# A change to a kernel

A Trainium2 kernel in raw Bass. Each change is traced through the code before it is run; then its result is given, and at the end why.

## The inputs

The reference program's inputs, by name, type and shape:

~~~text
x: float32 [3125, 256]
src: int32 [50000]
dst: int32 [50000]
L0_gnn_weight: float32 [256, 256]
L0_gnn_attn_l: float32 [4, 64]
L0_gnn_attn_r: float32 [4, 64]
L0_ffn_attention_mask: float32 [8, 1, 1, 128]
L0_ffn_wr: float32 [256, 1]
L0_ffn_br: float32 [1]
L0_ffn_w1: float32 [256, 1024]
L0_ffn_b1: float32 [1024]
L0_ffn_w2: float32 [1024, 256]
L0_ffn_b2: float32 [256]
L1_gnn_W: float32 [256, 256]
L1_gnn_b: float32 [256]
L1_ffn_W_fx: float32 [256, 512]
L1_ffn_b_fx: float32 [512]
L1_ffn_W_x: float32 [256, 512]
L1_ffn_b_x: float32 [512]
L1_ffn_W_slice: float32 [64, 64]
L1_ffn_b_slice: float32 [64]
L1_ffn_W_q: float32 [64, 64]
L1_ffn_W_k: float32 [64, 64]
L1_ffn_W_v: float32 [64, 64]
L1_ffn_W_out: float32 [512, 256]
L1_ffn_b_out: float32 [256]
L1_ffn_temperature: float32 [1, 8, 1, 1]
L2_gnn_W: float32 [256, 256]
L2_gnn_b: float32 [256]
L2_ffn_router_w: float32 [8, 256]
L2_ffn_w1: float32 [8, 256, 256]
L2_ffn_b1: float32 [8, 256]
L2_ffn_w2: float32 [8, 256, 256]
L2_ffn_b2: float32 [8, 256]
L3_gnn_W: float32 [256, 8, 32]
L3_gnn_att_src: float32 [8, 32]
L3_gnn_att_dst: float32 [8, 32]
L3_gnn_bias: float32 [256]
L3_ffn_Wr: float32 [256, 8]
L3_ffn_br: float32 [8]
L3_ffn_W1: float32 [8, 256, 512]
L3_ffn_b1: float32 [8, 512]
L3_ffn_W2: float32 [8, 512, 256]
L3_ffn_b2: float32 [8, 256]
L3_ffn_gamma: float32 [256]
L3_ffn_beta: float32 [256]
~~~

## The kernel

This version passes the check below. Parts that the changes do not touch are left out, as marked.

~~~python
import concourse.bass as bass
from concourse import mybir
from contextlib import ExitStack
F32 = mybir.dt.float32
I32 = mybir.dt.int32
BF16 = mybir.dt.bfloat16
ALU = mybir.AluOpType
ACT = mybir.ActivationFunctionType
AX = mybir.AxisListType
ds = bass.ds
P = 128
D = 256
KB = D // P
N_NODES = 3125
N_EDGES = 50000
NT = (N_NODES + P - 1) // P
REST = N_NODES - (NT - 1) * P
CH = 5
NC = NT // CH
CW = CH * P
HALF = CW // 2
ROW = 264
ET = 392
SLOTS = 416
# ... lines 25 to 31 stand in the diff
ORDER = ("g0", "f0", "g1", "t1", "g2", "m2", "g3", "f3", "n3")
GNNS = ("g0", "g1", "g2", "g3")
BIG_NUM = 3.0e38
# ... lines 35 to 40 stand in the diff
    def __init__(self, sem):
        self.sem, self.done, self.turn = sem, 0, 0
    def mark(self, ins):
        ins.then_inc(self.sem, 1)
        self.done += 1
    def sync(self, eng):
        eng.wait_ge(self.sem, self.turn + self.done)
    def step(self, eng, ins):
        self.mark(ins)
        self.sync(eng)
# ... lines 51 to 55 left out
def build(nc, a, out):
    ctx = ExitStack()
    with ctx:
        def sb(name, shape, dt=F32):
            return ctx.enter_context(nc.sbuf_tensor(name, shape, dt))
        sems = {}
        def sem(name):
            if name not in sems:
                sems[name] = ctx.enter_context(nc.semaphore(name))
            return sems[name]
        X = sb("X", [P, NT * D])
        ACC = sb("ACC", [P, NT * ROW])
        BIG = sb("BIG", [P, 12800])
        XS = sb("XS", [P, CH * D])
# ... lines 70 to 72 left out
        WG = sb("WG", [P, KB * 272])
        SW = sb("SW", [P, CH * 512])
# ... lines 75 to 82 stand in the diff
        IOTAB = sb("IOTAB", [P, P], BF16)
        ZEROB = sb("ZEROB", [P, NT], BF16)
# ... lines 85 to 95 left out
        DINV = sb("DINV", [P, NT])
        DEG = sb("DEG", [P, NT])
        SMALL = sb("SMALL", [P, 6 * 200])
        IDN = sb("IDN", [P, 2 * NT], I32)
        SLI = sb("SLI", [P, 4], I32)
        SLF = sb("SLF", [P, 16])
        TMP = sb("TMP", [P, 2 * ROW])
        COEF = sb("COEF", [P, NT])
        CSTB = sb("CSTB", [P, 13 * D])
        B1 = sb("B1", [P, 16])
        PB = [ctx.enter_context(nc.psum_tensor(f"PB{i}", [P, 512], F32)) for i in range(8)]
# ... lines 107 to 112 stand in the diff
        dst2 = SW[:, 0:ET].bitcast(I32)
        dlo = SW[:, ET:2 * ET].bitcast(I32)
        dhi = SW[:, 2 * ET:3 * ET].bitcast(I32)
        dlob = SW[:, 3 * ET:3 * ET + ET // 2].bitcast(BF16)
        dhib = SW[:, 4 * ET:4 * ET + ET // 2].bitcast(BF16)
        HB = 7
        H_TURNS = ET // (2 * HB)
        H_EARLY = 8
        ob = OH[:, 0:HB * P].bitcast(BF16)
        oa = TMP[:, 0:HB * NT].bitcast(BF16)
        slot_src = SW[:, 0:512].bitcast(I32)
        slot_dst = SW[:, 512:1024].bitcast(I32)
        slot_srcf = SW[:, 1024:1536]
        slot_dstf = SW[:, 1536:2048]
# ... lines 127 to 137 left out
        BOUTB = CSTB[:, 11 * D:12 * D]
        LBIAS = CSTB[:, 9 * D:11 * D]
        SWT = BIG[:, :]
        VW, MO, MM = ACC[0:64, 0:2048], ACC[0:64, 2048:3072], ACC[:, 4096:5120]
        TOKT = XS[:, 0:1024]
        WSUM = SMALL[:, 200:712]
        NORM, RN, RNB, KT, VT = SW[0:1, 0:512], SW[0:1, 512:1024], SW[0:64, 512:1024], SW[0:64, 1024:1536], SW[0:64, 1536:2048]
        TOK, QT, ATT, ATTT = XT[0:64, 0:512], XT[0:64, 512:1024], SW[0:64, 0:512], SW[0:64, 2048:2560]
        ROUTER = CSTB[:, 12 * D:12 * D + 16]
        B2D = ACC[0:8 * CH, 0:CH * D]
        COMBW = SMALL[:, 960:960 + P]
        COMB = COMBW[:, 0:8 * CH]
# ... lines 150 to 156 stand in the diff
        def chunks(eng, body):
            with eng.Fori(0, NC - 1) as c:
                body(c, True)
            body(NC - 1, False)
# ... lines 161 to 163 left out
            return (c + 1, j + k - CH) if more else None
        block = ctx.enter_context(nc.Block())
# ... lines 166 to 178 stand in the diff
            sp.dma_start(CSTB[:, D:2 * D], a["L0_gnn_attn_r"].rearrange("h d -> (h d)").partition_broadcast(P)).then_inc(sem("ld_w0"), 16)
            def store_table(st):
                for c in range(NC):
                    sp.wait_ge(sem("rows"), rows_before(st) + AHEAD + (c + 1) * CH)
                    sp.dma_start(table[c * CW:(c + 1) * CW, :].rearrange("(t p) c -> p t c", p=P),
                                 ACC[:, c * CH * ROW:(c + 1) * CH * ROW].rearrange("p (t c) -> p t c", c=ROW)).then_inc(sem("table_stored"), 16)
                    sp.wait_ge(sem("table_stored"), (GNNS.index(st) * NC + c + 1) * 16)
# ... lines 186 to 190 left out
            sp.dma_start(CSTB[:, 2 * D:3 * D], a["L0_ffn_b2"].partition_broadcast(P)).then_inc(sem("ld_f0"), 16)
            sp.dma_start(CSTB[:, 3 * D:4 * D], a["L0_ffn_wr"].rearrange("a b -> (a b)").partition_broadcast(P)).then_inc(sem("ld_f0"), 16)
            sp.dma_start(SLF[:, 15:16], a["L0_ffn_br"].partition_broadcast(P)).then_inc(sem("ld_f0"), 16)
# ... lines 194 to 196 left out
            sp.dma_start(RANKROW, wtab.rearrange("a b -> (a b)").partition_broadcast(P)).then_inc(sem("f0_rankrow"), 16)
# ... lines 198 to 204 stand in the diff
            sp.dma_start(WA[0:64, 2048:4096].rearrange("p (h c) -> p h c", h=8), a["L1_ffn_W_xT"].rearrange("(h p) c -> p h c", p=64)).then_inc(sem("ld_t1"), 16)
# ... lines 206 to 210 left out
            sp.dma_start(BOUTB, a["L1_ffn_b_out"].partition_broadcast(P)).then_inc(sem("ld_t1"), 16)
            sp.dma_start(BFX, a["L1_ffn_b_fx"].rearrange("(a n) -> a n", a=1)).then_inc(sem("ld_t1"), 16)
            sp.dma_start(TEMPC, a["L1_ffn_temperature"].rearrange("a h b c -> (a h b c)").partition_broadcast(P)).then_inc(sem("ld_t1"), 16)
            sp.dma_start(BSL, a["L1_ffn_b_slice"].partition_broadcast(P)).then_inc(sem("ld_t1"), 16)
# ... lines 215 to 221 stand in the diff
            sp.dma_start(WB[:, :].rearrange("p (e b c) -> p e b c", e=8, b=KB), a["L2_ffn_w2"].rearrange("e (b p) c -> p e b c", p=P)).then_inc(sem("ld_m2"), 16)
# ... lines 223 to 225 left out
            sp.wait_ge(sem("m2_b2zero"), 1)
# ... lines 227 to 235 stand in the diff
            sp.wait_ge(sem("f3_chosen"), 1)
            e = [sp.value_load(CHOSEN[0:1, k:k + 1], min_val=0, max_val=7) for k in range(2)]
            one = lambda name, k: a[name][ds(e[k], 1)]
# ... lines 239 to 243 left out
            for k in range(2):
                sp.dma_start(WB[:, k * 1024:(k + 1) * 1024].rearrange("p (b c) -> p b c", b=4),
                             one("L3_ffn_W2", k).rearrange("e (b p) c -> p (e b) c", p=P)).then_inc(sem("ld_f3b"), 16)
                sp.dma_start(CSTB[:, k * D:(k + 1) * D], one("L3_ffn_b2", k).rearrange("e c -> (e c)").partition_broadcast(P)).then_inc(sem("ld_f3b"), 16)
# ... lines 248 to 252 left out
            sp.dma_start(out[(NT - 1) * P:N_NODES, :], X[0:REST, (NT - 1) * D:NT * D]).then_inc(sem("stored"), 16)
            sp.wait_ge(sem("stored"), (NC + 1) * 16)
        @block.gpsimd
        def _(g):
# ... lines 257 to 266 left out
            g.wait_ge(sem("table_stored"), 16 * NC)
            g.wait_ge(sem("ld_idn"), 32)
            for t in range(NT):
                g.indirect_dma_start(out=BIG[:, t * ROW:(t + 1) * ROW], out_offset=None, in_=table,
                                     in_offset=bass.IndirectOffsetOnAxis(ap=IDN[:, t:t + 1], axis=0)).then_inc(sem("g0_gathered"), 16)
                g.indirect_dma_start(out=ACC[:, t * ROW:(t + 1) * ROW], out_offset=None, in_=table,
                                     in_offset=bass.IndirectOffsetOnAxis(ap=IDN[:, NT + t:NT + t + 1], axis=0)).then_inc(sem("g0_gathered"), 16)
            g.wait_ge(sem("slot_tile"), 1)
            for k in range(4):
                g.indirect_dma_start(out=slot_src[:, k * P:(k + 1) * P], out_offset=None, in_=a["src"].rearrange("(t e) -> t e", e=P),
                                     in_offset=bass.IndirectOffsetOnAxis(ap=SLI[:, k:k + 1], axis=0)).then_inc(sem("ld_slots"), 16)
                g.indirect_dma_start(out=slot_dst[:, k * P:(k + 1) * P], out_offset=None, in_=a["dst"].rearrange("(t e) -> t e", e=P),
                                     in_offset=bass.IndirectOffsetOnAxis(ap=SLI[:, k:k + 1], axis=0)).then_inc(sem("ld_slots"), 16)
            def gather_slots(tb, st):
                g.wait_ge(sem("table_stored"), (GNNS.index(tb) + 1) * NC * 16)
                g.wait_ge(sem("slots_ready"), 1)
                g.tensor_copy(IDX[:, 0:GRP], SRCI[:, 0:GRP]).then_inc(sem(f"{st}_ix"), 1)
                with g.Fori(0, TURNS) as i:
                    for q in range(NG):
                        n = i * BODY + q * GRP
                        r = (q + 1) % NG
                        g.wait_ge(sem(f"{st}_mm"), BODY + n - 2 * GRP)
                        g.wait_ge(sem(f"{st}_ix"), i * NG + q + 1)
                        g.tensor_copy(IDX[:, r * GRP:(r + 1) * GRP], SRCI[:, ds(n + GRP, GRP)]).then_inc(sem(f"{st}_ix"), 1)
                        for k in range(q * GRP, (q + 1) * GRP):
# ... lines 292 to 298 stand in the diff
                for j in range(CH):
                    n = c * CH + j
# ... lines 301 to 307 stand in the diff
                                     in_offset=bass.IndirectOffsetOnAxis(ap=IDX[:, k:k + 1], axis=0)).then_inc(sem("a3_in0"), 16)
            with g.Fori(0, NC) as c:
                g.wait_ge(sem("a3_out"), c + 1)
                acc = ACC[:, ds(c * CH * ROW, CH * ROW)].rearrange("p (t c) -> p t c", c=ROW)[:, :, 0:D]
                g.tensor_tensor(acc, acc, CSTB[:, 6 * D:7 * D].unsqueeze(1).to_broadcast([P, CH, D]), ALU.add).then_inc(sem("a3_biased"), 1)
        @block.tensor
        def _(pe):
            pe.sem_inc(sem("tp"), AHEAD)
            pe.wait_ge(sem("cst"), 6)
            def turn(st, c, j):
# ... lines 318 to 320 left out
                for b in range(KB):
                    mm = pe.transpose(PB[j % 2][:, b * P:(b + 1) * P], XS[:, j * D + b * P:j * D + (b + 1) * P], IDENT[:, :])
                mm.then_inc(sem("tp"), 1)
            def project(st, width):
                pe.sem_inc(sem(f"{st}_mm"), AHEAD)
                def body(c, more):
                    for j in range(CH):
                        at = ahead(c, j, 2, more)
                        if at:
                            turn(st, *at)
                        n = c * CH + j
                        pe.wait_ge(sem("xt"), tiles_before(st) + AHEAD + n + 1)
                        pe.wait_ge(sem("rows"), rows_before(st) + AHEAD + n + 1 - CH)
                        for b in range(KB):
                            mm = pe.matmul(PB[2 + j][:, 0:width], XT[:, b * CW + j * P:b * CW + (j + 1) * P],
                                           WG[:, b * GW:b * GW + width], start=(b == 0), stop=(b == KB - 1))
                        mm.then_inc(sem(f"{st}_mm"), 1)
# ... lines 338 to 354 left out
            project("g0", ROW)
# ... lines 356 to 360 left out
            for k in range(4):
# ... lines 362 to 367 stand in the diff
                def body(c, more):
                    pe.wait_ge(sem("xt"), tiles_before(st) + AHEAD + c * CH + CH)
                    pe.wait_ge(*ready1)
                    for h in range(8):
                        n = c * 8 + h
                        pe.wait_ge(sem(f"{st}_act"), AHEAD + n + 1 - 2)
                        for s in range(2):
                            for b in range(KB):
                                mm = pe.matmul(PB[2 + 2 * (h % 2) + s][:, 0:HALF], w1[:, b * 1024 + h * P:b * 1024 + (h + 1) * P],
                                               XT[:, b * CW + s * HALF:b * CW + (s + 1) * HALF], start=(b == 0), stop=(b == KB - 1))
                        mm.then_inc(sem(f"{st}_hid"), 1)
                    if more:
                        for j in range(CH):
                            turn(st, c + 1, j)
                    pe.wait_ge(sem(f"{st}_act"), AHEAD + c * 8 + 8)
                    pe.wait_ge(*ready2)
                    for j in range(CH):
                        n = c * CH + j
                        pe.wait_ge(sem(f"{st}_out"), AHEAD + n + 1 - (1 if j == 0 else 2))
                        for h in range(8):
                            mm = pe.matmul(PB[6 + j % 2][:, 0:D], HT[:, h * CW + j * P:h * CW + (j + 1) * P], w2[:, h * D:(h + 1) * D],
                                           start=(h == 0), stop=(h == 7))
                        mm.then_inc(sem(f"{st}_y"), 1)
                for j in range(CH):
                    turn(st, 0, j)
                chunks(pe, body)
            pe.wait_ge(sem("f0_score"), 1)
            pe.transpose(PB[2][0:NT, 0:P], COEF[:, :], IDENT[:, :]).then_inc(sem("f0_scoreP"), 1)
            pe.wait_ge(sem("ld_f0"), 16 * 6)
            pe.wait_ge(sem("f0_scoreT"), 1)
# ... lines 398 to 413 stand in the diff
                pe.wait_ge(sem("ld_t1"), 16 * 12)
                pe.wait_ge(sem("a1_acc"), BODY + SLOTS)
# ... lines 416 to 445 left out
                def body(c, more):
                    for j in range(CH):
                        for k, part in ((2, lambda cc, jj: turn(st, cc, jj)), (1, logits)):
                            at = ahead(c, j, k, more)
                            if at:
                                part(*at)
                        tokens(c, j)
# ... lines 453 to 480 left out
                for h in range(8):
                    o = slice(h * 64, h * 64 + 64)
                    mm = pe.transpose(PB[6][0:64, o], ATT[:, o], IDENT[0:64, 0:64])
# ... lines 484 to 490 left out
                for n in range(NT):
                    if n > 1:
                        pe.wait_ge(sem(f"{st}_out"), n - 1)
                    for b in range(4):
                        mm = pe.matmul(PB[4 + n % 2][:, 0:D], SWT[:, b * NT * P + n * P:b * NT * P + (n + 1) * P], MM[:, b * D:(b + 1) * D],
# ... lines 496 to 502 stand in the diff
                pe.sem_inc(sem(f"{st}_hid"), AHEAD)
# ... lines 504 to 512 left out
                def body(c, more):
# ... lines 514 to 538 left out
                    pe.transpose(PB[2][:, 0:P], COMBW, IDENT[:, :]).then_inc(sem(f"{st}_combT"), 1)
# ... lines 540 to 546 left out
                chunks(pe, body)
            pe.wait_ge(sem("ld_m2"), 16 * 9)
            experts("m2")
            def sum_attended(st):
                regs = [pe.alloc_register(f"{st}_win{k}") for k in range(GRP)]
                def turned(g, r, first):
                    pe.wait_ge(sem(f"{st}_oh"), g + 1)
                    for s in range(2):
                        if not first:
                            pe.wait_ge(sem(f"{st}_tpc"), 2 * g + s - 1)
                        for k in range(4):
                            o = (r * GRP + s * 4 + k) * P
                            mm = pe.transpose(PB[4 + s][:, k * P:(k + 1) * P], OH4[:, o:o + P], IDENT[:, :])
                        mm.then_inc(sem(f"{st}_turned"), 1)
# ... lines 561 to 567 stand in the diff
                                       AD.rearrange("p (a n) -> p a n", a=2)[:, :, ds(w, 8)], start=True, stop=True)
                    mm.then_inc(sem(f"{st}_ad"), 1)
                pe.sem_inc(sem(f"{st}_mm"), BODY)
# ... lines 571 to 574 left out
                with pe.Fori(0, TURNS) as i:
                    for q in range(NG):
                        g = i * NG + q
                        terms(g + 1, q + 1, (g + 1) * GRP)
                        pe.wait_ge(sem(f"{st}_scaled"), g + 1)
                        for k in range(GRP):
                            if k == 4:
                                turned(g + 2, (q + 2) % NG, False)
                            n = i * BODY + q * GRP + k
                            pe.wait_ge(sem(f"{st}_acc"), BODY + n + 1 - 4)
                            pe.matmul(PB[k % 4][:, 0:ROW], OH4[:, (q * GRP + k) * P:(q * GRP + k + 1) * P],
                                      G[:, (q * GRP + k) * ROW:(q * GRP + k + 1) * ROW], start=True, stop=True).then_inc(sem(f"{st}_mm"), 1)
# ... lines 587 to 594 stand in the diff
            mean = PB[0][0:1, 0:D]
            for t in range(NT):
                pe.matmul(mean, RSTD[:, t:t + 1], X[:, t * D:(t + 1) * D], start=(t == 0), stop=False)
# ... lines 598 to 608 stand in the diff
            mm.then_inc(sem("f3_logits"), 1)
            ffn("f3", WA, WB, (sem("ld_f3a"), 16 * 4), (sem("f3_weights"), 1))
        @block.scalar
        def _(act):
            act.sem_inc(sem("xt"), AHEAD)
            def ln_root(st):
                act.wait_ge(sem("var"), ORDER.index(st) + 1)
# ... lines 616 to 620 left out
            def project(st):
                with act.Fori(0, NC) as c:
                    for j in range(CH):
                        act.wait_ge(sem(f"{st}_mm"), AHEAD + c * CH + j + 1 - CH)
                        to_xt(st, c, j)
            def relus(st):
                act.wait_ge(sem(f"{st}_acc"), BODY + SLOTS)
                with act.Fori(0, NT) as t:
                    act.activation(BIG[:, ds(t * D, D)], ACC[:, ds(t * ROW, D)], ACT.Relu, scale=DINV[:, ds(t, 1)]).then_inc(sem(f"{st}_relu"), 1)
            def ffn(st, func, root=None):
                act.sem_inc(sem(f"{st}_act"), AHEAD)
                def body(c, more, first=False):
                    for h in range(8):
                        act.wait_ge(sem(f"{st}_hid"), AHEAD + c * 8 + h + 1)
                        k = 2 + 2 * (h % 2)
                        for s in range(2):
                            ins = act.activation(HT[:, h * CW + s * HALF:h * CW + (s + 1) * HALF], PB[k + s][:, 0:HALF], func, bias=B1[:, h:h + 1])
                        ins.then_inc(sem(f"{st}_act"), 1)
                        if h == 1 and root and not first:
                            root(c - 1)
                    if more:
                        for j in range(CH):
                            to_xt(st, c + 1, j)
# ... lines 644 to 664 left out
            def slices(st):
# ... lines 666 to 673 left out
                def body(c, more):
                    for j in range(CH):
                        for k, part in ((2, turned), (1, exps)):
                            at = ahead(c, j, k, more)
                            if at:
                                part(*at)
                        to_swt(st, c * CH + j)
# ... lines 681 to 699 left out
            def body(c, more):
                act.wait_ge(sem(f"{st}_sub"), c + 1)
                act.activation(COMB, COMB, ACT.Exp).then_inc(sem(f"{st}_exp"), 1)
                for h in range(16):
                    act.wait_ge(sem(f"{st}_hid"), AHEAD + c * 16 + h + 1)
                    for s in range(2):
                        ins = act.activation(HT[:, (h % 4) * CW + s * HALF:(h % 4) * CW + (s + 1) * HALF], PB[2 + 2 * (h % 2) + s][:, 0:HALF],
                                             ACT.Gelu, bias=B1[:, h:h + 1])
                    ins.then_inc(sem(f"{st}_act"), 1)
                if more:
                    for j in range(CH):
                        to_xt(st, c + 1, j)
# ... lines 712 to 729 left out
            with act.Fori(0, TURNS) as i:
                for q in range(NG):
                    g = i * NG + q
                    copy_turned(g + 2, q % 2)
                    exps(g + 1, (q + 1) % NG)
# ... lines 735 to 741 left out
            def root(c):
                act.wait_ge(sem("var"), ORDER.index("n3") + c + 1)
# ... lines 744 to 747 left out
        def _(v):
# ... lines 749 to 754 stand in the diff
            v.tensor_copy(IOTAB[:, :], IOTA[:, :]).then_inc(sem("iotab"), 1)
            v.wait_ge(sem("ld_dst"), 16)
            line.mark(v.tensor_scalar(dlo, dst2, P - 1, None, ALU.bitwise_and))
            line.step(v, v.tensor_scalar(dhi, dst2, 7, None, ALU.arith_shift_right))
            line.mark(v.tensor_copy(dlob, dlo))
            line.step(v, v.tensor_copy(dhib, dhi))
            v.wait_ge(sem("iotab"), 1)
            def count(first, turns):
                with v.Fori(0, turns) as i:
                    for r in range(2):
                        v.wait_ge(sem("h_used"), (first + i) * 2 + r + 1)
                        at = (first + i) * 2 * HB + r * HB
                        v.tensor_tensor(ob[:, r * HB * P:(r + 1) * HB * P].rearrange("p (k n) -> p k n", k=HB),
                                        IOTAB[:, :].unsqueeze(1).to_broadcast([P, HB, P]),
                                        dlob[:, ds(at, HB)].unsqueeze(2).to_broadcast([P, HB, P]), ALU.is_equal)
# ... lines 770 to 783 left out
            def moments(st):
# ... lines 785 to 794 left out
                v.wait_ge(sem("std"), ORDER.index(st) + 1)
# ... lines 796 to 813 left out
            v.wait_ge(sem("x_padded"), 1)
# ... lines 815 to 818 left out
            def project(st, width, scaled):
                def body(c, more):
                    for j in range(CH):
                        at = ahead(c, j, 3, more)
                        if at:
                            ln_apply(st, *at, False)
                        t = c * CH + j
                        v.wait_ge(sem(f"{st}_mm"), AHEAD + t + 1)
                        if scaled:
                            ins = v.tensor_scalar(tile(ACC, t, width, ROW), PB[2 + j][:, 0:width], DINV[:, ds(t, 1)], None, ALU.mult)
                        else:
                            ins = v.tensor_copy(tile(ACC, t, min(width, ROW), ROW), PB[2 + j][:, 0:min(width, ROW)])
                            if width > ROW:
                                ins = v.tensor_copy(AD[:, ds(t * 8, 8)], PB[2 + j][:, ROW:width])
                        ins.then_inc(sem("rows"), 1)
# ... lines 834 to 846 left out
            line.step(v, v.tensor_copy(SMALL[:, 64:64 + NT].bitcast(I32), SMALL[:, 32:32 + NT]))
            line.step(v, v.tensor_scalar(SMALL[:, 96:96 + NT].bitcast(I32), SMALL[:, 64:64 + NT].bitcast(I32), 7, None, ALU.arith_shift_right))
            line.step(v, v.tensor_copy(SMALL[:, 128:128 + NT], SMALL[:, 96:96 + NT].bitcast(I32)))
# ... lines 850 to 853 left out
            line.step(v, v.tensor_reduce(SLF[:, 0:4], le, AX.X, ALU.add))
# ... lines 855 to 860 stand in the diff
            line.mark(v.tensor_copy(slot_srcf, slot_src))
            line.step(v, v.tensor_copy(slot_dstf, slot_dst))
# ... lines 863 to 871 stand in the diff
            v.wait_ge(sem("slots_ready"), 1)
            v.wait_ge(sem("g0_gathered"), 16 * 2 * NT)
            heads = lambda buf: buf.rearrange("p (t c) -> p t c", c=ROW)
            al = ADS[:, 0:4 * NT].rearrange("p (t h) -> p t h", h=4)
            z2 = SMALL[:, 200:200 + 4 * NT].rearrange("p (t h) -> p t h", h=4)
            line.step(v, v.tensor_tensor(al, heads(ACC[:, :])[:, :, D:D + 4], heads(BIG[:, 0:NT * ROW])[:, :, D + 4:D + 8], ALU.add))
# ... lines 878 to 933 left out
            for c in range(NC):
# ... lines 935 to 940 left out
                for j in range(CH):
                    t = c * CH + j
                    v.wait_ge(sem("f0_y"), t + 1)
                    v.tensor_tensor(TMP[:, (j % 2) * D:(j % 2 + 1) * D], PB[6 + j % 2][:, 0:D], CSTB[:, 2 * D:3 * D], ALU.add).then_inc(sem("f0_out"), 1)
# ... lines 945 to 947 left out
            def sum_slots(st, width):
                v.sem_inc(sem(f"{st}_acc"), BODY)
                def onehot(half, first):
                    v.tensor_tensor(OH[:, half * GRP * P:(half + 1) * GRP * P].rearrange("p (k n) -> p k n", k=GRP),
                                    IOTA[:, :].unsqueeze(1).to_broadcast([P, GRP, P]),
# ... lines 953 to 961 stand in the diff
                        for k in range(GRP):
                            row = v.snap(regs[k], min_val=0, max_val=(NT - 1) * ROW)
                            v.wait_ge(sem(f"{st}_mm"), BODY + n0 + k + 1)
# ... lines 965 to 970 stand in the diff
            def gcn(st, sums, bias):
                moments(st)
                project(st, D, True)
                v.wait_ge(sem("table_stored"), (GNNS.index(st) + 1) * NC * 16)
# ... lines 975 to 977 left out
                with v.Fori(0, NC) as c:
                    line.enter(c, CH)
                    for j in range(CH):
                        t = c * CH + j
                        line.mark(v.scalar_tensor_tensor(tile(ACC, t, D, ROW), bias, T1[:, ds(t, 1)], tile(ACC, t, D, ROW), ALU.mult, ALU.add))
# ... lines 983 to 1022 left out
            def normalise(c, j):
# ... lines 1024 to 1029 left out
                v.tensor_scalar(sm, sm, MASK[:, ds(n, 1)], None, ALU.mult).then_inc(sem(f"{st}_rs"), 1)
                v.wait_ge(sem(f"{st}_rs"), n + 1)
                v.tensor_tensor(g8(w), g8(w), sm.unsqueeze(2).to_broadcast([P, 8, 64]), ALU.mult).then_inc(sem(f"{st}_sw"), 1)
            def body(c, more):
                for j in range(CH):
                    at = ahead(c, j, 3, more)
                    if at:
                        apply(*at)
                    normalise(c, j)
                    at = ahead(c, j, 1, more)
                    if at:
                        shift(*at)
# ... lines 1042 to 1078 left out
            for k in range(4):
                line.mark(v.tensor_copy(MM[0:64, k * D:(k + 1) * D], PB[k][0:64, 0:D]))
                ins = v.tensor_copy(MO[:, k * D:(k + 1) * D], PB[k][0:64, D:2 * D])
            ins.then_inc(sem(f"{st}_mout"), 1)
# ... lines 1083 to 1119 left out
            def body(c, more):
# ... lines 1121 to 1152 left out
                for k in range(3):
                    w = min(512, CH * D - k * 512)
                    xx = X[:, ds(c * CH * D + k * 512, w)]
                    ins = v.tensor_tensor(xx, xx, PB[3 + k][:, 0:w], ALU.add)
                ins.then_inc(sem(f"{st}_b2"), 1)
                v.wait_ge(sem(f"{st}_b2"), AHEAD + c + 1)
                chunk_stats(c)
            with v.Fori(0, NC - 1) as c:
                line.enter(c, per)
                body(c, True)
            line.leave(NC - 1, per)
# ... lines 1164 to 1182 stand in the diff
            line.step(v, v.tensor_tensor(h8(bound), h8(a_dst), UM.unsqueeze(1).to_broadcast([P, NT, 8]), ALU.add))
            line.step(v, v.tensor_scalar(slope, bound, 0.2, None, ALU.mult))
            v.tensor_tensor(bound, bound, slope, ALU.max).then_inc(sem(f"{st}_ad"), 1)
            v.wait_ge(sem("table_stored"), (GNNS.index(st) + 1) * NC * 16)
            line.step(v, v.memset(ACC[:, :], 0.0))
            st = "a3"
            v.sem_inc(sem(f"{st}_acc"), BODY)
            r8 = lambda buf: buf.rearrange("p (k h) -> p k h", h=8)
            def onehot(r, first):
                v.tensor_tensor(OH4[:, r * GRP * P:(r + 1) * GRP * P].rearrange("p (k n) -> p k n", k=GRP),
                                IOTA[:, :].unsqueeze(1).to_broadcast([P, GRP, P]),
                                DREL[:, ds(first, GRP)].unsqueeze(2).to_broadcast([P, GRP, P]), ALU.is_equal).then_inc(sem(f"{st}_oh"), 1)
            def logits(g, r, gathered):
                v.wait_ge(sem(f"{st}_in{r}"), gathered)
# ... lines 1197 to 1204 left out
            def scale(g, r, first, count):
                if first == 0:
                    v.wait_ge(sem(f"{st}_exp"), g + 1)
                for k in range(first, first + count):
                    row = G[:, (r * GRP + k) * ROW:(r * GRP + k + 1) * ROW]
                    chans = row[:, 0:D].rearrange("p (h d) -> p h d", h=8)
                    ins = v.tensor_tensor(chans, chans, row[:, D:D + 8].unsqueeze(2).to_broadcast([P, 8, 32]), ALU.mult)
                if first + count == GRP:
                    ins.then_inc(sem(f"{st}_scaled"), 1)
# ... lines 1214 to 1217 left out
            regs = [v.alloc_register(f"{st}_row{k}") for k in range(GRP)]
            per = 3
            with v.Fori(0, TURNS) as i:
                line.enter(i, per * NG)
                for q in range(NG):
                    g = i * NG + q
                    n0 = i * BODY + q * GRP
                    v.wait_ge(sem(f"{st}_mm"), BODY + n0)
                    onehot((q + 3) % NG, n0 + 3 * GRP)
                    v.load(regs, WROW[0:1, ds(n0, GRP)])
                    for k in range(GRP):
# ... lines 1229 to 1233 left out
                        v.wait_ge(sem(f"{st}_mm"), BODY + n0 + k + 1)
                        v.wait_ge(sem(f"{st}_acc"), BODY + n0 + k)
                        dst = ACC[:, ds(row, ROW)]
                        v.tensor_tensor(dst, dst, PB[k % 4][:, 0:ROW], ALU.add).then_inc(sem(f"{st}_acc"), 1)
            line.leave(TURNS, per * NG)
            v.wait_ge(sem(f"{st}_acc"), BODY + SLOTS)
# ... lines 1240 to 1248 left out
            def body(c, more):
                if more:
                    scaled_sums(c + 1)
                v.wait_ge(sem("a3_biased"), c + 1)
                line.step(v, v.scalar_tensor_tensor(chunk(X, c), chunk(ACC, c, D, ROW), 0.0, chunk(X, c), ALU.max, ALU.add))
                chunk_stats(c)
            scaled_sums(0)
            with v.Fori(0, NC - 1) as c:
                line.enter(c, 1)
                body(c, True)
            line.leave(NC - 1, 1)
            body(NC - 1, False)
            st = "f3"
            moments(st)
# ... lines 1263 to 1273 stand in the diff
            def softmax8(n):
# ... lines 1275 to 1282 left out
            line.step(v, v.tensor_scalar(P2, R, float(N_NODES), None, ALU.mult))
# ... lines 1284 to 1307 left out
            v.scalar_tensor_tensor(CSTB[:, 0:D], CSTB[:, D:2 * D], SMALL[:, 51:52], CSTB[:, 0:D], ALU.mult, ALU.add).then_inc(sem(f"{st}_weights"), 1)
# ... lines 1309 to 1322 left out
            def finish(c):
                v.wait_ge(sem("std"), ORDER.index("n3") + c + 1)
# ... lines 1325 to 1334 left out
            def body(c, first, more):
                v.wait_ge(sem("xs"), tiles_before(st) + c * CH + CH)
                for j in range(CH):
                    line.mark(v.tensor_tensor(tile(ACC, c * CH + j, D, ROW), XS[:, j * D:(j + 1) * D], CSTB[:, 0:D], ALU.add))
                line.sync(v)
                if more:
                    for j in range(CH):
                        ln_apply(st, c + 1, j, False)
                if not first:
                    finish(c - 1)
                for j in range(CH):
                    t = c * CH + j
                    o = tile(ACC, t, D, ROW)
                    v.wait_ge(sem(f"{st}_y"), t + 1)
                    v.tensor_tensor(o, PB[6 + j % 2][:, 0:D], o, ALU.add).then_inc(sem(f"{st}_out"), 1)
                    v.wait_ge(sem(f"{st}_out"), AHEAD + t + 1)
                    v.bn_stats(tile(ST6, t, 6, 6), o).then_inc(sem("bn"), 1)
                out_moments(c)
# ... lines 1353 to 1381 left out
~~~

## The check

Each version is built for the chip and then run in the instruction-level simulator with its race detector on. The run must end, and the outputs must be finite and agree with the reference within bounds. A version can fail by a data race, a semaphore race, a deadlock, NaN or inf, wrong values, a read of memory that it has not written, or a refusal by the build. The simulator fills memory that was never written with NaN and refuses most reads of bytes that still belong to an earlier tile. The race detector takes semaphore waits and drains, with what follows from them, as order. Queue order serves between TensorE's matmuls and transposes, except in the row-tile case below; on another engine it does not order a compute instruction's write after an earlier compute instruction's read, whatever the distance. It also counts as data races, when nothing orders them, two engines on one PSUM bank and 32-partition quadrant, reads included; two matmuls from different row tiles of one tiling mode into one bank and quadrant; and two Pool instructions in which different Q7 cores both read or both write the same 16 partitions, the cores being counted from each operand's start partition. A wait on an engine's compute instruction covers its earlier compute instructions. Most reads of SBUF or PSUM bytes last written under another tensor's name are refused, padding included.

## Change 1, to the kernel above

~~~diff
--- before.py
+++ after.py
@@ -25,7 +25,11 @@
 GRP = 8
 NG = 4
 BODY = GRP * NG
+TG = 6
+RING = TG * GRP
 TURNS = SLOTS // BODY
+T_GROUPS = ET // GRP
+S_GROUPS = SLOTS // GRP
 LN_EPS = 1e-5
 KSEL = 1561
 CAP3 = float(-(-N_NODES * 5 // 4 // 8))
@@ -35,6 +39,8 @@
 AHEAD = 5
 def tiles_before(st):
     return NT * ORDER.index(st)
+def groups_at(q):
+    return (T_GROUPS - q + TG - 1) // TG
 def rows_before(st):
     return NT * GNNS.index(st)
 class Chain:
@@ -75,8 +81,9 @@
         OH = sb("OH", [P, 2 * GRP * P])
         SRCI = sb("SRCI", [P, SLOTS + GRP * NG], I32)
         DREL = sb("DREL", [P, SLOTS + GRP * NG])
-        IDX = sb("IDX", [P, NG * GRP], I32)
+        IDX = sb("IDX", [P, TG * GRP], I32)
         WROW = sb("WROW", [1, 512], I32)
+        TROW = sb("TROW", [1, 512], I32)
         IDENT = sb("IDENT", [P, P])
         ONES = sb("ONES", [P, P])
         IOTA = sb("IOTA", [P, P])
@@ -107,6 +114,10 @@
         table = nc.dram_tensor("table", (NT * P, ROW), F32, kind="Internal").ap()
         wtab = nc.dram_tensor("wtab", (1, NT * P), F32, kind="Internal").ap()
         G = BIG[:, 0:BODY * ROW]
+        GT = BIG[:, 0:RING * ROW]
+        TSRC = CSTB[:, 0:ET + GRP].bitcast(I32)
+        tile_src = SW[:, 2048:2560].bitcast(I32)
+        tile_srcf = SW[:, 0:512]
         RANKROW = BIG[:, 5120:5120 + NT * P]
         JUNK = BIG[:, 5120 + NT * P:5120 + 2 * NT * P]
         HT = BIG[:, 0:8 * CW]
@@ -150,7 +161,7 @@
         COMBT = SMALL[0:8 * CH, 800:800 + P]
         AD = SMALL[:, 0:16 * NT]
         OH4, OHT = WA, WB
-        WHEAD = sb("WHEAD", [1, 512], I32)
+        WHEAD = XS[0:1, 0:512].bitcast(I32)
         WR, BR = CSTB[:, 12 * D + 16:12 * D + 32], CSTB[:, 12 * D + 32:12 * D + 40]
         CHOSEN = sb("CHOSEN", [1, 2], I32)
         dvec = Chain(sem("dve_line"))
@@ -166,13 +177,15 @@
         @block.sync
         def _(sp):
             sp.dma_start(dst2, a["dst"].rearrange("(p c) -> p c", p=P)).then_inc(sem("ld_dst"), 16)
-            sp.wait_ge(sem("x_padded"), 1)
+            sp.wait_ge(sem("x_padded"), 2)
             sp.dma_start(X[:, 0:(NT - 1) * D].rearrange("p (t c) -> p t c", c=D),
                          a["x"][0:(NT - 1) * P, :].rearrange("(t p) c -> p t c", p=P)).then_inc(sem("ld_x"), 16)
             sp.dma_start(X[0:REST, (NT - 1) * D:NT * D], a["x"][(NT - 1) * P:N_NODES, :]).then_inc(sem("ld_x"), 16)
             with nc.allow_non_contiguous_dma(reason="edge index columns"):
                 sp.dma_start(IDN[:, 0:NT], a["dst"][0:NT * P].rearrange("(t p) -> p t", p=P)).then_inc(sem("ld_idn"), 16)
                 sp.dma_start(IDN[:, NT:2 * NT], a["src"][0:NT * P].rearrange("(t p) -> p t", p=P)).then_inc(sem("ld_idn"), 16)
+            sp.dma_start(tile_src[:, 0:3 * P].rearrange("p (k e) -> p k e", k=3), a["src"][0:3 * P * P].rearrange("(k p e) -> p k e", k=3, p=P)).then_inc(sem("ld_tsrc"), 16)
+            sp.dma_start(tile_src[0:ET - 3 * P, 3 * P:4 * P], a["src"][3 * P * P:ET * P].rearrange("(p e) -> p e", e=P)).then_inc(sem("ld_tsrc"), 16)
             wg = WG[:, :].rearrange("p (b c) -> p b c", b=KB)
             sp.dma_start(wg[:, :, 0:D], a["L0_gnn_weight"].rearrange("(b p) c -> p b c", p=P)).then_inc(sem("ld_w0"), 16)
             sp.dma_start(CSTB[:, 0:D], a["L0_gnn_attn_l"].rearrange("h d -> (h d)").partition_broadcast(P)).then_inc(sem("ld_w0"), 16)
@@ -198,7 +211,7 @@
             for n, name in ((4, "L1_gnn_b"), (5, "L2_gnn_b"), (6, "L3_gnn_bias"), (7, "L3_ffn_gamma"), (8, "L3_ffn_beta")):
                 sp.dma_start(CSTB[:, n * D:(n + 1) * D], a[name].partition_broadcast(P)).then_inc(sem("ld_bias"), 16)
             sp.wait_ge(sem("g0_mm"), AHEAD + NT)
-            sp.dma_start(wg[:, :, 0:D], a["L1_gnn_W"].rearrange("(b p) c -> p b c", p=P)).then_inc(sem("ld_w1"), 16)
+            sp.dma_start(wg[:, :, 0:D], a["L1_gnn_W"].rearrange("(b p) c -> p b c", p=P)).then_inc(sem("ld_wg"), 16)
             store_table("g1")
             sp.wait_ge(sem("f0_y"), NT)
             sp.dma_start(WA[:, 1024:2048].rearrange("p (b c) -> p b c", b=KB), a["L1_ffn_W_fx"].rearrange("(b p) c -> p b c", p=P)).then_inc(sem("ld_t1"), 16)
@@ -215,7 +228,7 @@
             sp.wait_ge(sem("t1_mout"), 1)
             sp.dma_start(MM[64:P, :], MO).then_inc(sem("t1_moved"), 16)
             sp.wait_ge(sem("g1_mm"), AHEAD + NT)
-            sp.dma_start(wg[:, :, 0:D], a["L2_gnn_W"].rearrange("(b p) c -> p b c", p=P)).then_inc(sem("ld_w2"), 16)
+            sp.dma_start(wg[:, :, 0:D], a["L2_gnn_W"].rearrange("(b p) c -> p b c", p=P)).then_inc(sem("ld_wg"), 16)
             store_table("g2")
             sp.wait_ge(sem("t1_out"), NT)
             sp.dma_start(WA[:, :].rearrange("p (e b c) -> p e b c", e=8, b=KB), a["L2_ffn_w1"].rearrange("e (b p) c -> p e b c", p=P)).then_inc(sem("ld_m2"), 16)
@@ -227,9 +240,10 @@
             for j in range(CH):
                 sp.dma_start(B2D[j * 8:(j + 1) * 8, j * D:(j + 1) * D], a["L2_ffn_b2"]).then_inc(sem("ld_m2"), 16)
             sp.wait_ge(sem("g2_mm"), AHEAD + NT)
-            sp.dma_start(wg[:, :, 0:D], a["L3_gnn_W"].rearrange("(b p) h d -> p b (h d)", p=P)).then_inc(sem("ld_w3"), 16)
-            sp.dma_start(CSTB[:, 0:D], a["L3_gnn_att_src"].rearrange("h d -> (h d)").partition_broadcast(P)).then_inc(sem("ld_w3"), 16)
-            sp.dma_start(CSTB[:, D:2 * D], a["L3_gnn_att_dst"].rearrange("h d -> (h d)").partition_broadcast(P)).then_inc(sem("ld_w3"), 16)
+            sp.dma_start(wg[:, :, 0:D], a["L3_gnn_W"].rearrange("(b p) h d -> p b (h d)", p=P)).then_inc(sem("ld_wg"), 16)
+            sp.wait_ge(sem("a2_acc"), BODY + SLOTS)
+            sp.dma_start(CSTB[:, 0:D], a["L3_gnn_att_src"].rearrange("h d -> (h d)").partition_broadcast(P)).then_inc(sem("ld_wg"), 16)
+            sp.dma_start(CSTB[:, D:2 * D], a["L3_gnn_att_dst"].rearrange("h d -> (h d)").partition_broadcast(P)).then_inc(sem("ld_wg"), 16)
             store_table("g3")
             sp.dma_start(WR.rearrange("p (b e) -> p b e", b=KB), a["L3_ffn_Wr"].rearrange("(b p) e -> p b e", p=P)).then_inc(sem("ld_wr"), 16)
             sp.dma_start(BR, a["L3_ffn_br"].partition_broadcast(P)).then_inc(sem("ld_wr"), 16)
@@ -292,7 +306,25 @@
                             g.indirect_dma_start(out=G[:, k * ROW:(k + 1) * ROW], out_offset=None, in_=table,
                                                  in_offset=bass.IndirectOffsetOnAxis(ap=IDX[:, k:k + 1], axis=0)).then_inc(sem(f"{st}_in{q}"), 16)
                 g.wait_ge(sem(f"{st}_ix"), TURNS * NG + 1)
-            gather_slots("g1", "a1")
+            def gather_tiles(tb, st):
+                g.wait_ge(sem("table_stored"), (GNNS.index(tb) + 1) * NC * 16)
+                g.wait_ge(sem("slots_ready"), 1)
+                g.tensor_copy(IDX[:, 0:GRP], TSRC[:, 0:GRP]).then_inc(sem(f"{st}_ix"), 1)
+                def body(i, groups):
+                    for q in range(groups):
+                        n = (i * TG + q) * GRP
+                        r = (q + 1) % TG
+                        g.wait_ge(sem(f"{st}_mm"), BODY + n - 2 * GRP)
+                        g.wait_ge(sem(f"{st}_ix"), i * TG + q + 1)
+                        g.tensor_copy(IDX[:, r * GRP:(r + 1) * GRP], TSRC[:, ds(n + GRP, GRP)]).then_inc(sem(f"{st}_ix"), 1)
+                        for k in range(q * GRP, (q + 1) * GRP):
+                            g.indirect_dma_start(out=GT[:, k * ROW:(k + 1) * ROW], out_offset=None, in_=table,
+                                                 in_offset=bass.IndirectOffsetOnAxis(ap=IDX[:, k:k + 1], axis=0)).then_inc(sem(f"tiles_in{q}"), 16)
+                with g.Fori(0, T_GROUPS // TG) as i:
+                    body(i, TG)
+                body(T_GROUPS // TG, T_GROUPS % TG)
+                g.wait_ge(sem(f"{st}_ix"), T_GROUPS + 1)
+            gather_tiles("g1", "a1")
             g.sem_inc(sem("t1_wsum"), AHEAD)
             g.wait_ge(sem("t1_fold"), 1)
             with g.Fori(0, NC) as c:
@@ -301,7 +333,7 @@
                     g.wait_ge(sem("t1_sw"), n + 1)
                     g.wait_ge(sem("t1_wsum"), AHEAD + n)
                     g.tensor_tensor(WSUM, WSUM, SW[:, j * 512:(j + 1) * 512], ALU.add).then_inc(sem("t1_wsum"), 1)
-            gather_slots("g2", "a2")
+            gather_tiles("g2", "a2")
             gather_slots("g3", "a3")
             for k in range(GRP):
                 g.indirect_dma_start(out=G[:, k * ROW:(k + 1) * ROW], out_offset=None, in_=table,
@@ -362,6 +394,10 @@
                 pe.transpose(PB[4][:, k * P:(k + 1) * P], slot_srcf[:, k * P:(k + 1) * P], IDENT[:, :])
                 pe.transpose(PB[5][:, k * P:(k + 1) * P], slot_dstf[:, k * P:(k + 1) * P], IDENT[:, :])
                 mm = pe.matmul(PB[6][0:1, k * P:(k + 1) * P], SLF[:, 4 + k:5 + k], IDENT[:, :], start=True, stop=True)
+                pe.matmul(PB[3][0:1, k * P:(k + 1) * P], SLF[:, 8 + k:9 + k], IDENT[:, :], start=True, stop=True)
+            pe.wait_ge(sem("tile_rows"), 1)
+            for k in range(4):
+                mm = pe.transpose(PB[7][:, k * P:(k + 1) * P], tile_srcf[:, k * P:(k + 1) * P], IDENT[:, :])
             mm.then_inc(sem("slotsT"), 1)
             def ffn(st, w1, w2, ready1, ready2):
                 pe.sem_inc(sem(f"{st}_hid"), AHEAD)
@@ -398,16 +434,25 @@
             ffn("f0", WA, WB, (sem("ld_f0"), 16 * 6), (sem("ld_f0"), 16 * 6))
             def sum_slots(st, width):
                 pe.sem_inc(sem(f"{st}_mm"), BODY)
-                with pe.Fori(0, TURNS) as i:
-                    for q in range(NG):
-                        pe.wait_ge(sem(f"{st}_in{q}"), 16 * GRP * (i + 1))
-                        pe.wait_ge(sem(f"{st}_oh"), i * NG + q + 1)
+                regs = [pe.alloc_register(f"{st}_tile{k}") for k in range(GRP)]
+                def body(i, groups, tiles):
+                    for q in range(groups):
+                        n0 = (i * TG + q) * GRP
+                        if q < tiles:
+                            pe.wait_ge(sem(f"tiles_in{q}"), 16 * GRP * (i + 1 + (st == "a2") * groups_at(q)))
+                        pe.wait_ge(sem(f"{st}_oh"), i * TG + q + 1)
+                        pe.load(regs, TROW[0:1, ds(n0, GRP)])
                         for k in range(GRP):
-                            n = i * BODY + q * GRP + k
-                            pe.wait_ge(sem(f"{st}_acc"), BODY + n + 1 - GRP)
+                            t = pe.snap(regs[k], min_val=0, max_val=(RING - 1) * ROW)
+                            pe.wait_ge(sem(f"{st}_acc"), BODY + n0 + k + 1 - GRP)
                             pe.matmul(PB[k][:, 0:width], OH[:, ((q % 2) * GRP + k) * P:((q % 2) * GRP + k + 1) * P],
-                                      G[:, (q * GRP + k) * ROW:(q * GRP + k) * ROW + width], start=True, stop=True).then_inc(sem(f"{st}_mm"), 1)
-            pe.wait_ge(sem("ld_w1"), 16)
+                                      GT[:, ds(t, width)], start=True, stop=True).then_inc(sem(f"{st}_mm"), 1)
+                with pe.Fori(0, S_GROUPS // TG) as i:
+                    body(i, TG, TG)
+                body(S_GROUPS // TG, S_GROUPS % TG, T_GROUPS % TG)
+                for r in regs:
+                    pe.free_register(r)
+            pe.wait_ge(sem("ld_wg"), 16)
             project("g1", D)
             sum_slots("a1", D)
             def slices(st):
@@ -496,7 +541,7 @@
                                        start=(b == 0), stop=(b == 3))
                     mm.then_inc(sem(f"{st}_y"), 1)
             slices("t1")
-            pe.wait_ge(sem("ld_w2"), 16)
+            pe.wait_ge(sem("ld_wg"), 32)
             project("g2", D)
             sum_slots("a2", D)
             def experts(st):
@@ -561,7 +606,7 @@
                 def terms(g, r, n0):
                     pe.wait_ge(sem(f"{st}_tpc"), 2 * g + 2)
                     pe.wait_ge(sem(f"{st}_z"), g)
-                    pe.load(regs, WHEAD[0:1, ds(n0, GRP)] if not isinstance(n0, int) else WHEAD[0:1, n0:n0 + GRP])
+                    pe.load(regs, WHEAD[0:1, ds(n0, GRP)])
                     for k in range(GRP):
                         w = pe.snap(regs[k], min_val=0, max_val=(NT - 1) * 8)
                         mm = pe.matmul(PB[6 + r % 2][:, k * 16:k * 16 + 16].rearrange("p (a h) -> p a h", a=2), OHT[:, ((r % 2) * GRP + k) * P:((r % 2) * GRP + k + 1) * P],
@@ -587,8 +632,8 @@
             pe.wait_ge(sem("g3_weights"), 1)
             project("g3", 272)
             pe.wait_ge(sem("g3_umax"), 1)
-            pe.transpose(PB[0][0:8, 0:P], SMALL[:, 800:808], IDENT[:, :]).then_inc(sem("g3_uT"), 1)
-            pe.wait_ge(sem("g3_udiag"), 1)
+            pe.transpose(PB[0][0:8, 0:P], SMALL[:, 800:808], IDENT[:, :]).then_inc(sem("g3_u"), 1)
+            pe.wait_ge(sem("g3_umax"), 2)
             pe.matmul(PB[0][:, 0:8], ONES[0:8, :], SMALL[0:8, 816:824], start=True, stop=True).then_inc(sem("g3_u"), 1)
             sum_attended("a3")
             pe.wait_ge(sem("f3_stats"), 1)
@@ -598,11 +643,11 @@
             for b in range(KB):
                 mm = pe.matmul(PB[0][0:1, b * P:(b + 1) * P], SMALL[:, 0:1], ONES[:, :], start=False, stop=(b == KB - 1))
             mm.then_inc(sem("f3_mean"), 1)
-            pe.wait_ge(sem("f3_meanrow"), 1)
+            pe.wait_ge(sem("f3_mean_sb"), 1)
             for b in range(KB):
                 mm = pe.matmul(PB[3 + b][:, 0:P], OH[0:1, D + b * P:D + (b + 1) * P], ONES[0:1, :], start=True, stop=True)
-            mm.then_inc(sem("f3_meancol"), 1)
-            pe.wait_ge(sem("f3_meanb"), 1)
+            mm.then_inc(sem("f3_mean"), 1)
+            pe.wait_ge(sem("f3_mean_sb"), 2)
             pe.wait_ge(sem("ld_wr"), 32)
             for b in range(KB):
                 mm = pe.matmul(PB[2][:, 0:8], OH[:, b * P:(b + 1) * P], WR[:, b * 8:b * 8 + 8], start=(b == 0), stop=(b == KB - 1))
@@ -749,6 +794,7 @@
             line = dvec
             v.sem_inc(sem("rows"), AHEAD)
             v.memset(X[:, (NT - 1) * D:NT * D], 0.0).then_inc(sem("x_padded"), 1)
+            v.memset(tile_src, 0).then_inc(sem("x_padded"), 1)
             line.mark(v.memset(ZEROB[:, :], 0.0))
             v.wait_ge(sem("cst"), 6)
             line.sync(v)
@@ -855,6 +901,12 @@
             line.step(v, v.tensor_tensor(SLF[:, 8:12], IOTAP[:, :], SLF[:, 0:4], ALU.subtract))
             line.step(v, v.tensor_scalar(SLF[:, 8:12], SLF[:, 8:12], float(ET - 1), None, ALU.min))
             v.tensor_copy(SLI[:, :], SLF[:, 8:12]).then_inc(sem("slot_tile"), 1)
+            line.step(v, v.tensor_scalar(SMALL[:, 0:4], SLF[:, 8:12], 1366.0, None, ALU.mult))
+            line.step(v, v.tensor_copy(SMALL[:, 4:8].bitcast(I32), SMALL[:, 0:4]))
+            line.step(v, v.tensor_scalar(SMALL[:, 8:12].bitcast(I32), SMALL[:, 4:8].bitcast(I32), 16, None, ALU.arith_shift_right))
+            line.step(v, v.tensor_copy(SMALL[:, 0:4], SMALL[:, 8:12].bitcast(I32)))
+            line.step(v, v.scalar_tensor_tensor(SLF[:, 8:12], SMALL[:, 0:4], -float(RING), SLF[:, 8:12], ALU.mult, ALU.add))
+            line.mark(v.tensor_scalar(SLF[:, 8:12], SLF[:, 8:12], float(ROW), None, ALU.mult))
             line.mark(v.tensor_scalar(SLF[:, 4:8], SLF[:, 0:4], float(ROW), None, ALU.mult))
             line.step(v, v.tensor_scalar(SLF[:, 0:4], SLF[:, 0:4], float(P), None, ALU.mult))
             v.wait_ge(sem("ld_slots"), 8 * 16)
@@ -863,9 +915,13 @@
             for k in range(4):
                 ins = v.tensor_scalar(slot_dstf[:, k * P:(k + 1) * P], slot_dstf[:, k * P:(k + 1) * P], SLF[:, k:k + 1], None, ALU.subtract)
             ins.then_inc(sem("slot_rows"), 1)
+            v.wait_ge(sem("ld_tsrc"), 32)
+            v.tensor_copy(tile_srcf, tile_src).then_inc(sem("tile_rows"), 1)
             v.wait_ge(sem("slotsT"), 1)
             v.tensor_copy(SRCI[:, 0:SLOTS], PB[4][:, 0:SLOTS])
             v.tensor_copy(DREL[:, 0:SLOTS], PB[5][:, 0:SLOTS])
+            v.tensor_copy(TSRC[:, 0:ET + GRP], PB[7][:, 0:ET + GRP])
+            v.tensor_copy(TROW[:, :], PB[3][0:1, 0:512])
             v.memset(SRCI[:, SLOTS:], 0)
             v.memset(DREL[:, SLOTS:], -1.0)
             v.tensor_copy(WROW[:, :], PB[6][0:1, 0:512]).then_inc(sem("slots_ready"), 1)
@@ -953,9 +1009,9 @@
                                     DREL[:, ds(first, GRP)].unsqueeze(2).to_broadcast([P, GRP, P]), ALU.is_equal).then_inc(sem(f"{st}_oh"), 1)
                 onehot(0, 0)
                 regs = [v.alloc_register(f"{st}_row{k}") for k in range(GRP)]
-                with v.Fori(0, TURNS) as i:
-                    for q in range(NG):
-                        n0 = i * BODY + q * GRP
+                def body(i, groups):
+                    for q in range(groups):
+                        n0 = (i * TG + q) * GRP
                         v.wait_ge(sem(f"{st}_mm"), BODY + n0)
                         onehot((q + 1) % 2, n0 + GRP)
                         v.load(regs, WROW[0:1, ds(n0, GRP)])
@@ -965,6 +1021,9 @@
                             v.wait_ge(sem(f"{st}_acc"), BODY + n0 + k)
                             dst = ACC[:, ds(row, width)]
                             v.tensor_tensor(dst, dst, PB[k][:, 0:width], ALU.add).then_inc(sem(f"{st}_acc"), 1)
+                with v.Fori(0, S_GROUPS // TG) as i:
+                    body(i, TG)
+                body(S_GROUPS // TG, S_GROUPS % TG)
                 v.wait_ge(sem(f"{st}_acc"), BODY + SLOTS)
                 for r in regs:
                     v.free_register(r)
@@ -1164,19 +1223,19 @@
             body(NC - 1, False)
             line.sync(v)
             st = "g3"
-            v.tensor_scalar(WHEAD[:, :], WROW[:, :], 255, None, ALU.bitwise_and).then_inc(sem(f"{st}_whead"), 1)
             moments(st)
-            v.wait_ge(sem("ld_w3"), 16 * 3)
+            v.wait_ge(sem("ld_wg"), 16 * 5)
             attention_columns(lambda b, k: WG[:, b * GW + D + 8 * k:b * GW + D + 8 * k + 8], CSTB[:, 0:D], CSTB[:, D:2 * D], 8, "g3_weights")
             project(st, 272, False)
             v.wait_ge(sem("rows"), rows_before(st) + AHEAD + NT)
+            line.step(v, v.tensor_scalar(WHEAD, WROW[:, :], 255, None, ALU.bitwise_and))
             UM = SMALL[:, 800:808]
             line.step(v, v.tensor_reduce(UM, ACC[:, :].rearrange("p (t c) -> p c t", c=ROW)[:, D:D + 8, :], AX.X, ALU.max))
             v.sem_inc(sem(f"{st}_umax"), 1)
-            v.wait_ge(sem(f"{st}_uT"), 1)
+            v.wait_ge(sem(f"{st}_u"), 1)
             line.step(v, v.tensor_reduce(SMALL[0:8, 808:809], PB[0][0:8, 0:P], AX.X, ALU.max))
-            v.tensor_scalar(SMALL[0:8, 816:824], IDENT[0:8, 0:8], SMALL[0:8, 808:809], None, ALU.mult).then_inc(sem(f"{st}_udiag"), 1)
-            v.wait_ge(sem(f"{st}_u"), 1)
+            v.tensor_scalar(SMALL[0:8, 816:824], IDENT[0:8, 0:8], SMALL[0:8, 808:809], None, ALU.mult).then_inc(sem(f"{st}_umax"), 1)
+            v.wait_ge(sem(f"{st}_u"), 2)
             line.step(v, v.tensor_copy(UM, PB[0][:, 0:8]))
             h8 = lambda buf: buf.rearrange("p (t h) -> p t h", h=8)
             a_dst, bound, slope = AD[:, 0:8 * NT], AD[:, 8 * NT:16 * NT], SMALL[:, 850:850 + 8 * NT]
@@ -1263,11 +1322,11 @@
             line.sync(v)
             v.tensor_reduce(SMALL[:, 0:1], NMR[:, :], AX.X, ALU.add).then_inc(sem(f"{st}_stats"), 1)
             v.wait_ge(sem(f"{st}_mean"), 1)
-            v.tensor_scalar(OH[0:1, D:2 * D], PB[0][0:1, 0:D], 1.0 / N_NODES, None, ALU.mult).then_inc(sem(f"{st}_meanrow"), 1)
-            v.wait_ge(sem(f"{st}_meancol"), 1)
+            v.tensor_scalar(OH[0:1, D:2 * D], PB[0][0:1, 0:D], 1.0 / N_NODES, None, ALU.mult).then_inc(sem(f"{st}_mean_sb"), 1)
+            v.wait_ge(sem(f"{st}_mean"), 2)
             for b in range(KB):
                 ins = v.tensor_copy(OH[:, b * P:(b + 1) * P], PB[3 + b][:, 0:P])
-            ins.then_inc(sem(f"{st}_meanb"), 1)
+            ins.then_inc(sem(f"{st}_mean_sb"), 1)
             R, S1, P2 = SMALL[:, 16:24], SMALL[:, 24:25], SMALL[:, 32:40]
             v.wait_ge(sem(f"{st}_logits"), 1)
             v.wait_ge(sem("ld_wr"), 32)
~~~

### Trace

**Step 1, the diff in order.**
- Constants: TG=6, RING=48, T_GROUPS=392/8=49, S_GROUPS=416/8=52; helper groups_at.
- Memory: IDX grows to 48 columns, TROW is new, GT=BIG[0:12672], TSRC=CSTB[0:400] as int32, tile_src=SW[2048:2560], tile_srcf=SW[0:512], WHEAD moves into XS row 0.
- SP: x_padded 2, two tile_src loads (ld_tsrc), ld_w1/2/3 merged into ld_wg, an a2_acc wait before CSTB[0:2D] is loaded.
- Pool: gather_tiles for a1 and a2, semaphores tiles_in0..5.
- PE: PB[3] row, PB[7] transposes, sum_slots through TROW registers, g3_u/g3_umax and f3_mean/f3_mean_sb merged.
- DVE: tile_src memset, ring offset arithmetic, TSRC/TROW copies, regrouped sum_slots, WHEAD later.

**Step 2, space.** IDX adds 64 B per partition. TROW adds the 2048 B that WHEAD gives back. The whole total cannot be formed, and growth is 64 B. GT ends at 48*264=12672 of 12800.

**Step 3, tile_src.** The memset raises x_padded to 2, and SP waits for 2. Both increments come from DVE in order. The first load puts src[(k*128+p)*128+e] at [p, k*128+e] for 384 tiles. The second covers 8 partitions, elements 49152 to 50176. That length agrees with dst viewed as 128 x 392. Columns for tiles 392..399 are the memset zeros. Only SP loads raise ld_tsrc, and the wait is for all 32.

**Step 4, tile_srcf over slot_src.** Is slot_src still being read? Its copy is marked, then `line.step(v, v.tensor_copy(slot_dstf, slot_dst))` waits, which covers it. PE waits tile_rows before the four PB[7] transposes, and DVE sets tile_rows before it waits slotsT, so no cycle forms. slotsT rides on the last PB[7] transpose; TensorE matmuls complete in program order, so PB[3..6] are covered.

**Step 5, banks 3 and 7.** PB[3] was last read by DVE in project g0, before the slot work. PE needs tile_rows for PB[7], and that follows DVE's earlier reads. The wait ahead of the PB[3] matmul is in left-out lines, though the same loop reads slot_srcf, which DVE makes after project g0. The later f0 writes to these banks need DVE's f0 output, made after the TSRC and TROW copies.

**Step 6, ring arithmetic.** Slot tile = min(slot − window, 391). 47*1366=64202 shifts to 0; 48*1366=65568 to 1; 95*1366=129770 to 1; 96*1366=131136 to 2; 383*1366=523178 to 7; 384*1366=524544 to 8; 391 gives 534106, 8. All are below 2^24, so exact in fp32. Offset = (tile−48*q)*264, at most 12408, equal to the snap bound. The in-place updates of SLF[8:12] are each separated by a step, and the SLI copy's read is followed by several waits before the first overwrite.

**Step 7, does the ring overwrite a live tile?** Gathering group G' has n=8G', and waits for BODY+n−16: slots 0..n−17 are done. The next slot n−16 has window at most 24, so needs tile n−40 or later. The gather replaces tiles n−48..n−41. It closes with no spare tile. In the other direction slot group G needs tiles up to 8G+7, group G at most, which PE has waited for. Last: body(8,4,1) waits tile group 48 and then uses it for slot groups 48..51.

**Step 8, tiles_in counts.** groups_at(0)=54//6=9, groups_at(1)=8, groups_at(5)=8. Pool issues groups 0..47 in eight trips plus group 48 in q=0: 9,8,8,8,8,8. a1 waits 128(i+1); a2 starts at 1280 for q=0 and 1152 for others. Can the next trip on the same semaphore fill a wait early? Group G+6 requires slots up to 8G+31 done, which lies after PE's wait for G. The semaphore never has two rounds in flight.

**Step 9, IDX.** Copy g+1 goes to slot (g+1)%6, last read by gathers of group g−5. The mm wait shows slot group g−3 done, so those gathers landed. Each group's gathers follow a wait on its copy, ix ≥ g+1. The last copy reads TSRC[392:400] and makes ix 50=T_GROUPS+1.

**Step 10, DVE and OH.** TG is even, so q%2 is group parity in both engines. DVE waits BODY+n0 before overwriting the other half. Last onehot reads DREL[416:424], set to −1. PE waits oh up to 52. The PB[k] handshakes are unchanged. TROW is filled before slots_ready and PE's first oh wait follows it. The registers are freed before sum_attended allocates.

**Step 11, BIG.** GT reaches past the old G into the JUNK and SWT ranges. Both gathers wait for their table to be fully stored, which follows f0 and t1 completely. Relu writes BIG after all accumulations; every gather has been waited for by PE by then.

**Step 12, CSTB[0:400].** g0's attention columns read it on DVE before TSRC is written, with many line waits between. The new SP wait on a2_acc precedes the overwrite. The last Pool copy reads columns 392..399 and CSTB[D:2D] overwrites them: is that copy ordered before SP? ix 50 is waited for only by Pool. The chain is copy, the eight group 48 gathers behind it on the same Pool queue, tiles_in0, PE, a2_acc, SP. Descriptors of these gathers are made on the Q7 cores, yet the Trainium skill's GPSIMD page says consecutive Pool instructions are no barrier between cores. Physically the chain is microseconds long. For the detector it holds if a Pool-issued gather's completion counts as covering the earlier Pool copy; it would otherwise be a data race. This stays open. Other users of CSTB[0:2D] between g0 and g3 are not in printed lines.

**Step 13, merged semaphores.** ld_wg: 16 before g1; the second load follows g1_mm, after PE's first wait; the next follows g2_mm, after PE's wait for 32; DVE waits 80, all five. g3_umax 1, g3_u 1, g3_umax 2, g3_u 2 alternate by handshake. f3_mean and f3_mean_sb alternate likewise.

**Step 14, WHEAD.** It is written after all g3 rows, so all XS transposes are done; its step precedes the umax increment PE waits on. w*264 & 255 = 8w, at most 192. A wait on the removed g3_whead in left-out lines cannot be checked; no printed line waits on it. Use of XS inside a3's left-out lines is also unseen.

**Step 15, forecast.** No certain fault was met. The riskiest access is the ring overwrite, closed by `g.wait_ge(sem(f"{st}_mm"), BODY + n - 2 * GRP)` with at most 24 windows. The weaker place is the last TSRC read against the CSTB load, ordered only through the gathers behind it. The version is expected to pass, with a data race as the alternative.

Verdict before the run: it passes the check (chance of passing: 69 in 100).

### Result

The version failed with a data race.

~~~text
RaceCondition: Single-core race (core 0)
WRITE(CSTB) without proper synchronization with prior op READ(CSTB) which is Pool instruction #970, but this WRITE is only synchronized with Pool instructions through #961. The current op is SDMA packets on HWDGE queue of SP (qSPDynamicHW) engines 0,1,2,3,4,5,6,7,8,9,10,11,12,13,14,15 (#64 on engine 0).
Prior Instruction I-990 :  PL TensorCopy wait:S[a2_ix]>=49 out=[dt.int32@IDX_set+8:[[48, 128], [1, 8]]] in=[dt.int32@CSTB_set+392:[[3328, 128], [1, 8]]]  update:S[a2_ix]++1
Current Instruction I-157 :  SP DMACopy out=[dt.float32@CSTB_set+256:[[3328, 128], [1, 256]]] in=[dt.float32@in_L3_gnn_att_dst_set:[[0, 128], [1, 256]]] queue=qSPDynamicHW mode=Copy oob_is_err=True cce_op=AluOpType.bypass single_packet=False ant_dge_precooked=True  update:S[ld_wg]+=16
~~~

## Trying a fix

Step 12 found it. READ(CSTB) is Pool #970, the a2 copy waiting at 49 and reading CSTB+392, width 8; the WRITE is SP's L3_gnn_att_dst load at +256. Ordering reaches only Pool #961. SP must wait for that copy's own increment, making a2_ix T_GROUPS + 1.

~~~diff
--- before.py
+++ after.py
@@ -243,4 +243,5 @@
             sp.dma_start(wg[:, :, 0:D], a["L3_gnn_W"].rearrange("(b p) h d -> p b (h d)", p=P)).then_inc(sem("ld_wg"), 16)
             sp.wait_ge(sem("a2_acc"), BODY + SLOTS)
+            sp.wait_ge(sem("a2_ix"), T_GROUPS + 1)
             sp.dma_start(CSTB[:, 0:D], a["L3_gnn_att_src"].rearrange("h d -> (h d)").partition_broadcast(P)).then_inc(sem("ld_wg"), 16)
             sp.dma_start(CSTB[:, D:2 * D], a["L3_gnn_att_dst"].rearrange("h d -> (h d)").partition_broadcast(P)).then_inc(sem("ld_wg"), 16)
~~~

The first copy and 49 loop copies bring a2_ix to exactly 50, so the wait covers every TSRC read before either CSTB load. Pool reaches 50 without needing these loads or the g3 table, so no cycle forms, and no later increment touches a2_ix. No memory or new semaphore is added. The main remaining risk is a second fault in the later a3 part, such as WHEAD in XS, whose other uses are partly left out. Chance of passing: 86 in 100.

The patched version passed the check.

The pass confirms that ordering the last `TSRC` copy before the load clears the race; the version was not run on a chip. The wait cures it, though the `a2_acc` wait kept above it is no longer needed for `TSRC`. "SP must wait for that copy's own increment" is too strong: leaving out the final copy in `gather_tiles`, whose indices no gather uses, would also serve, with the last `ix` wait lowered to `T_GROUPS`.

## Why change 1 failed

For the race detector the completion of a DMA issued by Pool carries what Pool had waited for or drained before issuing it, not a Pool instruction queued just ahead. Before the change the copies read `SRCI`, a tensor of its own that SP does not load.

For the race detector the read is unordered before the patch. Its result is dead: no a2 gather uses that `IDX[:, 8:16]`, and `gather_slots("g3", "a3")` rewrites it before use.

The trace in hindsight. Step 12 reached the right pair of accesses and noted that `a2_ix` 50 is waited for only by Pool. It then left the point open, and step 15 forecast a pass on the unproved assumption that a gather's completion covers an earlier Pool copy.

The printed order decides it: `g.wait_ge(sem(f"{st}_ix"), i * TG + q + 1)` stands before the copy, so the final gathers wait for 49, while the copy is the increment to 50. The later `g.wait_ge(sem(f"{st}_ix"), T_GROUPS + 1)` follows the gathers and gives SP nothing. The step also did not ask whether the copied indices are ever used, which would have separated the checker's objection from harm on a chip.

The 1366 products, the ring distance and the `tiles_in` totals recheck, and no second fault showed in the patched version.

To carry over. When a buffer read by a prefetching Pool copy is moved into memory that a later DMA reloads, check that the DMA is ordered after the last copy itself, for instance by its own semaphore, since for the race detector completion of a gather issued after that copy covers only what Pool waited for or drained before the gather.
